# Attention phase start-up: initialising the constant and shift rows of the operand stacks, and the engine that does it

A Trainium2 kernel in raw Bass, reviewed for correctness before it was run.

## The reference

~~~python
import numpy as np
import jax
import jax.numpy as jnp
def _softmax(x, axis=-1):
    return jax.nn.softmax(x, axis=axis)
def _gelu(x):
    return jax.nn.gelu(x, approximate=True)
def _silu(x):
    return jax.nn.silu(x)
def _sigmoid(x):
    return jax.nn.sigmoid(x)
def _layernorm(x, axis=-1, eps=1e-05):
    m = jnp.mean(x, axis=axis, keepdims=True)
    v = jnp.var(x, axis=axis, keepdims=True)
    return (x - m) / jnp.sqrt(v + eps)
def _scatter_add(tgt, idx, src, axis=0):
    return tgt.at[idx].add(src)
def _segment_sum(src, seg, n):
    return jax.ops.segment_sum(src, seg, n)
kernel_name = 'mk_hybrid_d1_jaxref_r8_42939f'
def setup_inputs(seed: int=0):
    np.random.seed(seed)
    _w = jnp.asarray
    def _L0_attn_a_setup():
        import jax, jax.numpy as jnp
        import numpy as np
        import math
        B, T, D_IN, D_OUT = (2, 256, 512, 512)
        N_HEADS, N_KV = (32, 8)
        HEAD_DIM = D_OUT // N_HEADS
        GROUP_SIZE = N_HEADS // N_KV
        ROPE_BASE = 500000.0
        CTX = 256
        def _rope_tables(head_dim, base, seq_len):
            inv_freq = 1.0 / base ** (jnp.arange(0, head_dim, 2, dtype=jnp.float32) / head_dim)
            t = jnp.arange(seq_len, dtype=jnp.float32)
            freqs = jnp.einsum('i,j->ij', t, inv_freq)
            return (jnp.cos(freqs), jnp.sin(freqs))
        def _apply_rope(x, cos, sin):
            x1, x2 = jnp.split(x, 2, axis=-1)
            c = cos[None, None]
            s = sin[None, None]
            return jnp.concatenate([x1 * c - x2 * s, x1 * s + x2 * c], axis=-1)
        key = jax.random.key(seed)
        ks = jax.random.split(key, 5)
        scale = 0.02
        return {'x': jax.random.normal(ks[0], (B, T, D_IN), dtype=jnp.float32), 'Wq': jax.random.normal(ks[1], (D_IN, D_OUT), dtype=jnp.float32) * scale, 'Wk': jax.random.normal(ks[2], (D_IN, N_KV * HEAD_DIM), dtype=jnp.float32) * scale, 'Wv': jax.random.normal(ks[3], (D_IN, N_KV * HEAD_DIM), dtype=jnp.float32) * scale, 'Wo': jax.random.normal(ks[4], (D_OUT, D_OUT), dtype=jnp.float32) * scale}
    _L0_attn_a_in = _L0_attn_a_setup()
    def _L0_attn_b_setup():
        import jax, jax.numpy as jnp
        import numpy as np
        import math
        B, L, D, H = (32, 64, 512, 32)
        HD = D // H
        key = jax.random.key(seed)
        ks = jax.random.split(key, 9)
        s = 1.0 / math.sqrt(D)
        return {'x': jax.random.normal(ks[0], (B, L, D), jnp.float32), 'Wq': jax.random.normal(ks[1], (D, D), jnp.float32) * s, 'bq': jax.random.normal(ks[2], (D,), jnp.float32) * s, 'Wk': jax.random.normal(ks[3], (D, D), jnp.float32) * s, 'bk': jax.random.normal(ks[4], (D,), jnp.float32) * s, 'Wv': jax.random.normal(ks[5], (D, D), jnp.float32) * s, 'bv': jax.random.normal(ks[6], (D,), jnp.float32) * s, 'Wo': jax.random.normal(ks[7], (D, D), jnp.float32) * s, 'bo': jax.random.normal(ks[8], (D,), jnp.float32) * s}
    _L0_attn_b_in = _L0_attn_b_setup()
    def _L0_ffn_setup():
        import jax, jax.numpy as jnp
        import numpy as np
        H = 512
        I = 1376
        R = 32
        NLEV = 16
        Q_ZERO = 7.5
        Q_STEP = 0.005
        LR_SCALE = 0.02
        def _qlinear(x, q, scale, A, Bm):
            w = (q.astype(jnp.float32) - Q_ZERO) * (scale * Q_STEP)[:, None]
            y = jnp.einsum('bsh,oh->bso', x, w)
            return y + LR_SCALE * (x @ A @ Bm)
        key = jax.random.key(seed)
        ks = jax.random.split(key, 13)
        B, S = (2, 256)
        inp = {'x': jax.random.normal(ks[0], (B, S, H), jnp.float32), 'gate_q': jax.random.randint(ks[1], (I, H), 0, NLEV, jnp.int32), 'gate_scale': jax.random.uniform(ks[2], (I,), jnp.float32), 'gate_A': jax.random.normal(ks[3], (H, R), jnp.float32), 'gate_B': jax.random.normal(ks[4], (R, I), jnp.float32), 'up_q': jax.random.randint(ks[5], (I, H), 0, NLEV, jnp.int32), 'up_scale': jax.random.uniform(ks[6], (I,), jnp.float32), 'up_A': jax.random.normal(ks[7], (H, R), jnp.float32), 'up_B': jax.random.normal(ks[8], (R, I), jnp.float32), 'down_q': jax.random.randint(ks[9], (H, I), 0, NLEV, jnp.int32), 'down_scale': jax.random.uniform(ks[10], (H,), jnp.float32), 'down_A': jax.random.normal(ks[11], (I, R), jnp.float32), 'down_B': jax.random.normal(ks[12], (R, H), jnp.float32)}
        return inp
    _L0_ffn_in = _L0_ffn_setup()
    _d = {'L0_attn_a_x': _L0_attn_a_in['x'], 'L0_attn_a_Wq': _L0_attn_a_in['Wq'], 'L0_attn_a_Wk': _L0_attn_a_in['Wk'], 'L0_attn_a_Wv': _L0_attn_a_in['Wv'], 'L0_attn_a_Wo': _L0_attn_a_in['Wo'], 'L0_attn_b_Wq': _L0_attn_b_in['Wq'], 'L0_attn_b_bq': _L0_attn_b_in['bq'], 'L0_attn_b_Wk': _L0_attn_b_in['Wk'], 'L0_attn_b_bk': _L0_attn_b_in['bk'], 'L0_attn_b_Wv': _L0_attn_b_in['Wv'], 'L0_attn_b_bv': _L0_attn_b_in['bv'], 'L0_attn_b_Wo': _L0_attn_b_in['Wo'], 'L0_attn_b_bo': _L0_attn_b_in['bo'], 'L0_ffn_gate_q': _L0_ffn_in['gate_q'], 'L0_ffn_gate_scale': _L0_ffn_in['gate_scale'], 'L0_ffn_gate_A': _L0_ffn_in['gate_A'], 'L0_ffn_gate_B': _L0_ffn_in['gate_B'], 'L0_ffn_up_q': _L0_ffn_in['up_q'], 'L0_ffn_up_scale': _L0_ffn_in['up_scale'], 'L0_ffn_up_A': _L0_ffn_in['up_A'], 'L0_ffn_up_B': _L0_ffn_in['up_B'], 'L0_ffn_down_q': _L0_ffn_in['down_q'], 'L0_ffn_down_scale': _L0_ffn_in['down_scale'], 'L0_ffn_down_A': _L0_ffn_in['down_A'], 'L0_ffn_down_B': _L0_ffn_in['down_B']}
    _x0 = _d['L0_attn_a_x']
    _d['L0_attn_a_x'] = jax.random.normal(jax.random.fold_in(jax.random.key(seed), 1), (4, 512, 512), dtype=_x0.dtype)
    del _x0
    return _d
def reference(L0_attn_a_x, L0_attn_a_Wq, L0_attn_a_Wk, L0_attn_a_Wv, L0_attn_a_Wo, L0_attn_b_Wq, L0_attn_b_bq, L0_attn_b_Wk, L0_attn_b_bk, L0_attn_b_Wv, L0_attn_b_bv, L0_attn_b_Wo, L0_attn_b_bo, L0_ffn_gate_q, L0_ffn_gate_scale, L0_ffn_gate_A, L0_ffn_gate_B, L0_ffn_up_q, L0_ffn_up_scale, L0_ffn_up_A, L0_ffn_up_B, L0_ffn_down_q, L0_ffn_down_scale, L0_ffn_down_A, L0_ffn_down_B):
    def _L0_attn_a_ref(x, Wq, Wk, Wv, Wo):
        import jax, jax.numpy as jnp
        import numpy as np
        import math
        B, T, D_IN, D_OUT = (2, 256, 512, 512)
        N_HEADS, N_KV = (32, 8)
        HEAD_DIM = D_OUT // N_HEADS
        GROUP_SIZE = N_HEADS // N_KV
        ROPE_BASE = 500000.0
        CTX = 256
        def _rope_tables(head_dim, base, seq_len):
            inv_freq = 1.0 / base ** (jnp.arange(0, head_dim, 2, dtype=jnp.float32) / head_dim)
            t = jnp.arange(seq_len, dtype=jnp.float32)
            freqs = jnp.einsum('i,j->ij', t, inv_freq)
            return (jnp.cos(freqs), jnp.sin(freqs))
        def _apply_rope(x, cos, sin):
            x1, x2 = jnp.split(x, 2, axis=-1)
            c = cos[None, None]
            s = sin[None, None]
            return jnp.concatenate([x1 * c - x2 * s, x1 * s + x2 * c], axis=-1)
        b, t, _ = x.shape
        cos, sin = _rope_tables(HEAD_DIM, ROPE_BASE, t)
        q = (x @ Wq).reshape(b, t, N_HEADS, HEAD_DIM).transpose(0, 2, 1, 3)
        k = (x @ Wk).reshape(b, t, N_KV, HEAD_DIM).transpose(0, 2, 1, 3)
        v = (x @ Wv).reshape(b, t, N_KV, HEAD_DIM).transpose(0, 2, 1, 3)
        q = _apply_rope(q, cos, sin)
        k = _apply_rope(k, cos, sin)
        k_h = jnp.repeat(k, GROUP_SIZE, axis=1)
        v_h = jnp.repeat(v, GROUP_SIZE, axis=1)
        scores = jnp.einsum('bhqd,bhkd->bhqk', q, k_h) / math.sqrt(HEAD_DIM)
        causal = jnp.triu(jnp.ones((t, t), dtype=bool), k=1)
        scores = jnp.where(causal[None, None], jnp.finfo(scores.dtype).min, scores)
        attn = jax.nn.softmax(scores, axis=-1)
        ctx = jnp.einsum('bhqk,bhkd->bhqd', attn, v_h)
        ctx = ctx.transpose(0, 2, 1, 3).reshape(b, t, D_OUT)
        return ctx @ Wo
    def _L0_attn_b_ref(x, Wq, bq, Wk, bk, Wv, bv, Wo, bo):
        import jax, jax.numpy as jnp
        import numpy as np
        import math
        B, L, D, H = (32, 64, 512, 32)
        HD = D // H
        b, l, d = x.shape
        h, hd = (H, HD)
        q = (x @ Wq.T + bq).reshape(b, l, h, hd).transpose(0, 2, 1, 3)
        k = (x @ Wk.T + bk).reshape(b, l, h, hd).transpose(0, 2, 1, 3)
        v = (x @ Wv.T + bv).reshape(b, l, h, hd).transpose(0, 2, 1, 3)
        scores = jnp.einsum('bhqd,bhkd->bhqk', q, k) / math.sqrt(hd)
        causal = jnp.tril(jnp.ones((l, l), bool))
        scores = jnp.where(causal, scores, -jnp.inf)
        att = jax.nn.softmax(scores, axis=-1)
        out = jnp.einsum('bhqk,bhkd->bhqd', att, v)
        out = out.transpose(0, 2, 1, 3).reshape(b, l, d)
        return out @ Wo.T + bo
    def _L0_ffn_ref(x, gate_q, gate_scale, gate_A, gate_B, up_q, up_scale, up_A, up_B, down_q, down_scale, down_A, down_B):
        import jax, jax.numpy as jnp
        import numpy as np
        H = 512
        I = 1376
        R = 32
        NLEV = 16
        Q_ZERO = 7.5
        Q_STEP = 0.005
        LR_SCALE = 0.02
        def _qlinear(x, q, scale, A, Bm):
            w = (q.astype(jnp.float32) - Q_ZERO) * (scale * Q_STEP)[:, None]
            y = jnp.einsum('bsh,oh->bso', x, w)
            return y + LR_SCALE * (x @ A @ Bm)
        g = _qlinear(x, gate_q, gate_scale, gate_A, gate_B)
        u = _qlinear(x, up_q, up_scale, up_A, up_B)
        h = jax.nn.silu(g) * u
        return _qlinear(h, down_q, down_scale, down_A, down_B)
    x = L0_attn_a_x
    x = x + _L0_attn_a_ref(_layernorm(x, axis=-1), L0_attn_a_Wq, L0_attn_a_Wk, L0_attn_a_Wv, L0_attn_a_Wo)
    x = x + _L0_ffn_ref(_layernorm(x, axis=-1), L0_ffn_gate_q, L0_ffn_gate_scale, L0_ffn_gate_A, L0_ffn_gate_B, L0_ffn_up_q, L0_ffn_up_scale, L0_ffn_up_A, L0_ffn_up_B, L0_ffn_down_q, L0_ffn_down_scale, L0_ffn_down_A, L0_ffn_down_B)
    x = x + _L0_attn_b_ref(_layernorm(x, axis=-1), L0_attn_b_Wq, L0_attn_b_bq, L0_attn_b_Wk, L0_attn_b_bk, L0_attn_b_Wv, L0_attn_b_bv, L0_attn_b_Wo, L0_attn_b_bo)
    x = x + _L0_ffn_ref(_layernorm(x, axis=-1), L0_ffn_gate_q, L0_ffn_gate_scale, L0_ffn_gate_A, L0_ffn_gate_B, L0_ffn_up_q, L0_ffn_up_scale, L0_ffn_up_A, L0_ffn_up_B, L0_ffn_down_q, L0_ffn_down_scale, L0_ffn_down_A, L0_ffn_down_B)
    return x
_drawn_inputs = setup_inputs
def setup_inputs(seed=0):
    import zlib
    import numpy as np
    out = dict(_drawn_inputs(seed))
    spreads = {}
    factors = {'L0_attn_a_Wq': 6.932,
     'L0_attn_a_Wk': 6.897,
     'L0_attn_b_Wq': 3.859,
     'L0_attn_b_bq': 8.0,
     'L0_attn_b_Wk': 3.97,
     'L0_attn_b_bk': 64.0,
     'L0_attn_b_Wv': 3.346,
     'L0_attn_b_bv': 8.0,
     'L0_attn_b_Wo': 3.295,
     'L0_attn_b_bo': 23.005}
    for name, (base, spread) in spreads.items():
        noise = np.random.default_rng([zlib.crc32(name.encode()), seed]).standard_normal(out[name].shape)
        drawn = base * np.exp(spread * noise) if base else spread * noise
        out[name] = jnp.asarray(drawn.astype(out[name].dtype))
    for name, factor in factors.items():
        out[name] = (out[name] * factor).astype(out[name].dtype)
    return out
~~~

## The kernel before

This version passed the check below.

Parts that the change does not touch are left out, as marked.

~~~python
from contextlib import ExitStack
import numpy as np
import concourse.bass as bass
from concourse import mybir
F32 = mybir.dt.float32
F32R = mybir.dt.float32r
BF16 = mybir.dt.bfloat16
F16 = mybir.dt.float16
I32 = mybir.dt.int32
ALU = mybir.AluOpType
ACT = mybir.ActivationFunctionType
AX_X = mybir.AxisListType.X
P = 128
BATCH, T, D = 4, 512, 512
NT = T // P
KD = D // P
HEADS, HD = 32, 16
KV_GQA = 8
ROPE_BASE = 500000.0
INTER, RANK = 1376, 32
NI = -(-INTER // P)
LAST = INTER - (NI - 1) * P
Q_ZERO, Q_STEP, LR_SCALE = 7.5, 0.005, 0.02
EPS = 1e-5
PARTS = 6
STK = PARTS * HD
MAXROW = STK
ROWS = STK + 4
SHIFT = 36.0
VW = 50
MASKED = -1.0e30
PAIRS = HEADS // 2
PCOLS = 2 * (512 + 384 + 256 + 128)
# ... lines 34 to 38 left out
class Phase:
    def __init__(self, nc):
        self.nc, self.held, self.stack = nc, [], ExitStack()
    def semaphore(self, name):
        self.held.append(self.stack.enter_context(self.nc.semaphore(name)))
# ... lines 44 to 54 left out
class Ring:
    def __init__(self, ctx, phase, nc, name, uses, slots, columns):
        self.slots = slots
        self.psum = ctx.enter_context(nc.psum_tensor(f"{name}_ring", [P, slots, columns], F32))
        self.place = {u: (i % slots, i // slots) for i, u in enumerate(uses)}
        count = [len(range(s, len(uses), slots)) for s in range(slots)]
        self.filled = [Signal(phase.semaphore(f"{name}_psum{s}_filled"), count[s])
                       for s in range(self.slots)]
        self.freed = [Signal(phase.semaphore(f"{name}_psum{s}_freed"), count[s], 1)
# ... lines 64 to 82 left out
def constants(ctx, nc):
    identf = ctx.enter_context(nc.sbuf_tensor("identf", [P, P], F32))
    identb = ctx.enter_context(nc.sbuf_tensor("identb", [P, P], BF16))
    mask_qk = ctx.enter_context(nc.sbuf_tensor("mask_qk", [P, P], BF16))
    mask_kq = ctx.enter_context(nc.sbuf_tensor("mask_kq", [P, P], BF16))
    made = ctx.enter_context(nc.semaphore("constants_cleared"))
# ... lines 89 to 104 left out
class Norm:
    def __init__(self, ctx, phase, nc, name, identf, x_dram):
        sb = lambda n, s, d: ctx.enter_context(nc.sbuf_tensor(f"{name}_{n}", s, d))
        sem = lambda n: phase.semaphore(f"{name}_{n}")
# ... lines 109 to 171 left out
class Timetable:
    SUB = 5
# ... lines 174 to 205 left out
class Banks:
    def __init__(self, phase, name, psum, n, table):
        self.psum, self.n, self.filled, self.freed, self.places, self.base = psum, n, [], [], {}, {}
        self.filled = [phase.semaphore(f"{name}_task_bank{i}_filled") for i in range(n)]
        self.freed = [phase.semaphore(f"{name}_task_bank{i}_freed") for i in range(n)]
# ... lines 211 to 244 left out
def attention(nc, phase, name, consts, x_dram, y_dram, w_dram, kv_heads, units, plan, head,
# ... lines 246 to 249 left out
    HU, KU = HEADS // units, kv_heads // units
    NQ, NKV = HU * HD, KU * HD
    NU = NQ + 2 * NKV
    OO = units * NU
    WN = OO + D
    NST = HU + KU
    TPARTS = -(-NST // 8)
    STEPS = PAIRS // units
    SUB = Timetable.SUB
    EW = 512
    NPF = 5
    table = Timetable(units, plan, head, TPARTS)
    HI, LO = 0, 1
    SLOT_HI, SLOT_MID, Q_LO, K_LO = 2, 3, 5, 1
    with ExitStack() as ctx:
        sb = lambda n, s, d: ctx.enter_context(nc.sbuf_tensor(f"{name}_{n}", s, d))
        sem = lambda n: phase.semaphore(f"{name}_{n}")
        scores = ctx.enter_context(nc.psum_tensor(f"{name}_scores", [P, 3, EW], F32))
        maxima = ctx.enter_context(nc.psum_tensor(f"{name}_maxima", [P, 2, EW], F32))
        av = ctx.enter_context(nc.psum_tensor(f"{name}_av", [P, EW], F32))
        banks = Banks(phase, name, ctx.enter_context(nc.psum_tensor(f"{name}_tasks", [P, 2, 512], F32)),
                      2, table)
        x = sb("x", [P, NT, D], F32)
        res = sb("res", [P, 2, D], F32)
        xt = sb("xt", [P, 2, KD, T], F32R)
        ct = sb("ct", [P, 2, KD, T], F32R)
        cx = sb("ctx", [P, NT, D], F32)
        w = sb("w", [P, 2, KD, WN], F32R)
        stacks = sb("stacks", [ROWS, 2, NST, T], BF16)
        v = sb("v", [P, 2, NT, KU, VW], BF16)
        staged = sb("staged", [P, NT, NST, PARTS, HD], BF16)
        rest = sb("rest", [P, 2, NU], F32)
        stats = sb("stats", [P, NT, 6], F32)
        mv = sb("mv", [P, NT, 2], F32)
        var = sb("var", [P, NT], F32)
        rstd = sb("rstd", [P, NT], F32)
        power = sb("power", [P, 1], F32)
        nmax = sb("nmax", [P, 2, NT, 2], F32)
        nrest = sb("nrest", [P, 2, NT, 2], F32)
        nparts = sb("nparts", [P, 2, NT, 2, 4], BF16)
        osum = sb("osum", [P, 8, HD], F32)
        rden = sb("rden", [P, 2, 8], F32)
        region = sb("region", [P, NPF * EW + 2 * PCOLS], F32)
        pf = region[:, 0:NPF * EW].rearrange("p (i n) -> p i n", i=NPF)
        ph = region[:, NPF * EW:NPF * EW + PCOLS].bitcast(F16).rearrange("p (i n) -> p i n", i=2)
        pl = region[:, NPF * EW + PCOLS:].bitcast(F16).rearrange("p (i n) -> p i n", i=2)
        wraw = region[:, 0:2 * WN].rearrange("p (i n) -> p i n", i=2)
        if rope:
            trig = sb("trig", [P, NT, 2, HD], F32)
            turned = sb("turned", [P, 2, NQ + NKV], F32)
        if biased:
            biasraw, biashi = region[:, 2 * WN:2 * WN + D], region[:, 2 * WN + D:2 * WN + 2 * D]
            selraw = region[:, 2 * WN + 2 * D:2 * WN + 2 * D + (units + 1) * P + 1]
            bias = sb("bias", [P, D], F32R)
            sel = sb("sel", [P, units + 1, P], F32R)
        w_loaded = [sem(f"w{i}_loaded") for i in range(2)]
        w_hi_made, w_lo_made = sem("w_hi_made"), sem("w_lo_made")
        extra_loaded, extra_hi, extra_made = sem("extra_loaded"), sem("extra_hi"), sem("extra_made")
        ones_set, shift_set, bias_cleared = sem("ones_set"), sem("shift_set"), sem("bias_cleared")
        UT = units * NT
        x_loaded = [Signal(sem(f"x{t}_loaded"), 16) for t in range(NT)]
        res_loaded = [Signal(sem(f"res{i}_loaded"), 32) for i in range(2)]
        stored = [Signal(sem(f"y{i}_stored"), 32, 16) for i in range(2)]
        stats_made = Signal(sem("stats_made"), NT)
        stats_seen = sem("stats_seen")
        aggregated = Signal(sem("aggregated"), NT)
        var_made = Signal(sem("var_made"), NT)
        rstd_made = Signal(sem("rstd_made"), NT)
        normed = Signal(sem("normed"), NT)
        xhi_made = Signal(sem("xhi_made"), NT)
        chi_made = Signal(sem("chi_made"), NT)
        rope_products = Signal(sem("rope_products"), UT)
        roped = Signal(sem("roped"), UT)
        qk_hi = Signal(sem("qk_hi"), UT)
        v_hi = Signal(sem("v_hi"), UT)
        qk_rest = Signal(sem("qk_rest"), UT)
        mid_made = Signal(sem("mid_made"), UT)
        low_made = Signal(sem("low_made"), UT, 2)
        replicated = Signal(sem("replicated"), UT)
        nmax_chain = Signal(sem("nmax_chain"), 3 * PAIRS)
        nmax_split = Signal(sem("nmax_split"), PAIRS)
        SB = [2, 2, 1]
        scores_filled = [Signal(sem(f"scores{i}_filled"), SB[i] * PAIRS) for i in range(3)]
        scores_freed = [Signal(sem(f"scores{i}_freed"), SB[i] * PAIRS, 1) for i in range(3)]
        MB = [3, 3]
        maxima_filled = [Signal(sem(f"maxima{i}_filled"), MB[i] * PAIRS) for i in range(2)]
        maxima_freed = [Signal(sem(f"maxima{i}_freed"), MB[i] * PAIRS, 1) for i in range(2)]
        plo_made = Signal(sem("plo_made"), SUB * PAIRS, NPF)
        av_made = Signal(sem("av_made"), PAIRS, 2)
        av_read = Signal(sem("av_read"), PAIRS, 3)
        rows_filled = Signal(sem("rows_filled"), PAIRS)
        rows_made = Signal(sem("rows_made"), PAIRS)
        ctx_made = Signal(sem("ctx_made"), PAIRS, 1)
        def split_cols(ap):
            return ap.rearrange("p (h d) -> p h d", d=HD)
        def unit(s):
            return s // STEPS
        def heads(s, i):
            h = 2 * (s % STEPS) + i
            return h, HU + h // rep, h // rep
        def stack_out(copy, eng, where, u, t, p):
            n = min(8, NST - 8 * p)
            src = banks.read(eng, where, ("T", u, t, p)).bitcast(BF16)[0:STK, 0:n * P]
            copy(stacks[0:STK, u % 2, 8 * p:8 * p + n, t * P:(t + 1) * P],
                 src.rearrange("p (h t) -> p h t", t=P)).then_inc(banks.is_free(where, ("T", u, t, p)), 1)
        if rope:
            MAXIMA_AT = ((1, ()), (1, ()), (2, (0, 1)), (2, (2, 3)), (2, (4, 5)))
        else:
            MAXIMA_AT = ((1, (4, 5)), (1, ()), (2, ()), (2, (0, 1)), (2, (2, 3)))
        FIRST = sum(len(ks) for ahead, ks in MAXIMA_AT if ahead == 2)
        TRANSPOSE_AT, ROWS_AT, VALUES_AT, FINISH_AT = 2, 3, 4, 0
        def following(region, b, s, ahead):
            if s + ahead < PAIRS:
                return b, s + ahead
            return (b + 1, s + ahead - PAIRS) if region is table.body else None
        def preceding(region, b, s, back):
            if s >= back:
                return b, s - back
            return (b - 1, s - back + PAIRS) if region is table.body else None
        block = ctx.enter_context(nc.Block())
        def whole(eng, part):
            part(table.head, ("head", 0), 0)
            with eng.Fori(0, BATCH - 1) as b:
                part(table.body, ("body", b), b)
            part(table.tail, ("tail", 0), BATCH - 1)
        @block.sync
        def _(sp):
            for i in range(2):
                sp.sem_inc(stored[i].sem, 16)
            for t in range(NT):
                sp.dma_start(x[:, t, :], x_dram[0, t]).then_inc(x_loaded[t].sem, 16)
            for f in range(KD):
                if f >= 2:
                    sp.wait_ge(w_lo_made, f - 1)
                sp.dma_start(wraw[:, f % 2, :], w_dram[:, f, :]).then_inc(w_loaded[f % 2], 16)
            if rope:
                sp.dma_start(trig[:].rearrange("p t a d -> p (t a d)"), rope_dram).then_inc(extra_loaded, 16)
            if biased:
                sp.wait_ge(bias_cleared, 1)
                sp.dma_start(biasraw[0:2 * (units + 1), :], bias_dram).then_inc(extra_loaded, 16)
                sp.dma_start(selraw, biassel_dram).then_inc(extra_loaded, 16)
            def next_tokens(b):
                for t in range(NT):
                    sp.wait_ge(xhi_made.sem, xhi_made.at(b, t + 1))
                    sp.dma_start(x[:, t, :], x_dram[b + 1, t]).then_inc(x_loaded[t].sem, 16)
            def residual(where, b):
                def load(t):
                    sp.wait_ge(stored[t % 2].sem, stored[t % 2].at(b, 16 * (t // 2)))
                    sp.dma_start(res[:, t % 2, :], x_dram[b, t]).then_inc(res_loaded[t % 2].sem, 16)
                load(0)
                load(1)
                for t in range(NT):
                    banks.emptied(sp, where, ("O", 0, t, 0))
                    sp.dma_start(y_dram[b, t], res[:, t % 2, :]).then_inc(stored[t % 2].sem, 16)
                    if t + 2 < NT:
                        load(t + 2)
            with sp.Fori(0, BATCH - 1) as b:
                next_tokens(b)
                residual(("body", b), b)
            residual(("tail", 0), BATCH - 1)
            for i in range(2):
                sp.wait_ge(stored[i].sem, stored[i].at(BATCH, 0))
        @block.gpsimd
        def _(pool):
            ones_rows = slice(MAXROW, ROWS)
            pool.memset(stacks[ones_rows, :, HU:NST, :], 1.0).then_inc(ones_set, 1)
            pool.wait_ge(ones_set, 1)
            pool.memset(v[:, :, :, :, 3 * HD:3 * HD + 1], 1.0).then_inc(ones_set, 1)
            pool.wait_ge(ones_set, 2)
            def part(region, where, b0):
                for pos, step in enumerate(region[0]):
                    for _, bb, _, t in table.started(region, pos + 2, 0, "X"):
                        pool.wait_ge(var_made.sem, var_made.at(b0 + bb, t + 1))
                        pool.tensor_tensor(rstd[:, t:t + 1], var[:, t:t + 1], power[:], ALU.pow)\
                            .then_inc(rstd_made.sem, 1)
                    for _, bb, u, t in table.started(region, pos, 3 if rope else 2, "P"):
                        k = u * NT + t
                        r = rest[:, k % 2, :]
                        pool.wait_ge(mid_made.sem, mid_made.at(b0 + bb, k + 1))
                        pool.tensor_tensor(staged[:, t, 0:HU, Q_LO, :], split_cols(r[:, 0:NQ]),
                                           staged[:, t, 0:HU, SLOT_MID, :], ALU.subtract)
                        pool.tensor_tensor(staged[:, t, HU:NST, K_LO, :], split_cols(r[:, NQ:NQ + NKV]),
                                           staged[:, t, HU:NST, SLOT_MID, :], ALU.subtract)
                        pool.tensor_tensor(v[:, u % 2, t, :, 2 * HD:3 * HD], split_cols(r[:, NQ + NKV:NU]),
                                           v[:, u % 2, t, :, HD:2 * HD], ALU.subtract)\
                            .then_inc(low_made.sem, 1)
                    if step is not None:
                        bs, s, i = step
                        b = b0 + bs
                        n = SUB * s + i
                        cols = slice(i * EW, (i + 1) * EW)
                        sbk, nth = i % 3, SB[i % 3] * s + i // 3
                        pool.wait_ge(scores_freed[sbk].sem, scores_freed[sbk].at(b, nth + 1))
                        pool.tensor_tensor(pl[:, s % 2, cols], pf[:, n % NPF, :], ph[:, s % 2, cols],
                                           ALU.subtract).then_inc(plo_made.sem, 1)
            whole(pool, part)
        @block.scalar
        def _(act):
            for sems in (banks.freed, [f.sem for f in scores_freed + maxima_freed]):
                for one in sems:
                    act.sem_inc(one, 1)
            act.sem_inc(av_read.sem, 3)
            act.sem_inc(ctx_made.sem, 1)
            act.sem_inc(low_made.sem, 2)
            act.sem_inc(plo_made.sem, NPF)
            act.sem_inc(av_made.sem, 2)
            for f in range(KD):
                act.wait_ge(w_loaded[f % 2], 16 * (f // 2 + 1))
                act.copy(w[:, HI, f, :], wraw[:, f % 2, :]).then_inc(w_hi_made, 1)
            if biased:
                act.wait_ge(extra_loaded, 32)
                act.copy(biashi.bitcast(F32R), biasraw)
                act.copy(sel[:].rearrange("p a n -> p (a n)"), selraw[:, 0:(units + 1) * P])\
                   .then_inc(extra_hi, 1)
                act.wait_ge(extra_made, 1)
            act.wait_ge(w_lo_made, KD)
            def part(region, where, b0):
                for pos, step in enumerate(region[0]):
                    for _, u, t, p in table.turned(region, pos, 1):
                        if p % 2 == 1:
                            stack_out(act.copy, act, where, u, t, p)
                    for kind, bb, _, t in table.started(region, pos, 1, "X", "C"):
                        src = banks.read(act, where, (kind, 0, t, 0)).rearrange("p (f t) -> p f t", f=KD)
                        dst, made = (xt, xhi_made) if kind == "X" else (ct, chi_made)
                        act.copy(dst[:, HI, :, t * P:(t + 1) * P], src).then_inc(made.sem, 1)
                    for _, bb, u, t in table.started(region, pos, 1, "P"):
                        psum = banks.read(act, where, ("P", u, t, 0))
                        if not rope:
                            act.copy(staged[:, t, :, SLOT_HI, :], split_cols(psum[:, 0:NQ + NKV]))\
                               .then_inc(qk_hi.sem, 1)
                        act.copy(v[:, u % 2, t, :, 0:HD], split_cols(psum[:, NQ + NKV:NU]))\
                           .then_inc(v_hi.sem, 1)
                    if rope:
                        for _, bb, u, t in table.started(region, pos, 2, "P"):
                            k = u * NT + t
                            act.wait_ge(roped.sem, roped.at(b0 + bb, k + 1))
                            act.copy(staged[:, t, :, SLOT_HI, :], split_cols(rest[:, k % 2, 0:NQ + NKV]))\
                               .then_inc(qk_hi.sem, 1)
                    for _, bb, u, t in table.started(region, pos, 3 if rope else 2, "P"):
                        k = u * NT + t
                        act.wait_ge(qk_rest.sem, qk_rest.at(b0 + bb, k + 1))
                        act.copy(staged[:, t, :, SLOT_MID, :], split_cols(rest[:, k % 2, 0:NQ + NKV]))
                        banks.emptied(act, where, ("P", u, t, 0))
                        act.copy(v[:, u % 2, t, :, HD:2 * HD], split_cols(rest[:, k % 2, NQ + NKV:NU]))\
                           .then_inc(mid_made.sem, 1)
                    if step is not None:
                        bs, s, i = step
                        b = b0 + bs
                        n = SUB * s + i
                        sbk, nth = i % 3, SB[i % 3] * s + i // 3
                        cols = slice(i * EW, (i + 1) * EW)
                        act.wait_ge(plo_made.sem, plo_made.at(b, n + 1 - NPF))
                        act.wait_ge(scores_filled[sbk].sem, scores_filled[sbk].at(b, nth + 1))
                        act.activation(pf[:, n % NPF, :], scores[:, sbk, :], ACT.Exp, scale=0.25)
                        if i == 0:
                            act.wait_ge(av_made.sem, av_made.at(b, s - 1))
                        act.activation(ph[:, s % 2, cols], scores[:, sbk, :], ACT.Exp, scale=0.25)\
                           .then_inc(scores_freed[sbk].sem, 1)
            whole(act, part)
        @block.vector
        def _(dve):
            dve.memset(power[:], -0.5)
            if biased:
                dve.memset(biasraw, 0.0).then_inc(bias_cleared, 1)
            dve.memset(stacks[MAXROW:ROWS, :, 0:HU, :], SHIFT).then_inc(shift_set, 1)
            for f in range(KD):
                dve.wait_ge(w_hi_made, f + 1)
                dve.tensor_tensor(w[:, LO, f, :], wraw[:, f % 2, :], w[:, HI, f, :].bitcast(F32),
                                  ALU.subtract).then_inc(w_lo_made, 1)
            if biased:
                dve.wait_ge(extra_hi, 1)
                dve.scalar_tensor_tensor(out=bias[:], in0=biashi, scalar=selraw[:, (units + 1) * P:],
                                         in1=biasraw, op0=ALU.mult, op1=ALU.add).then_inc(extra_made, 1)
            if rope:
                dve.wait_ge(extra_loaded, 16)
            def statistics(b, t):
                dve.wait_ge(x_loaded[t].sem, x_loaded[t].at(b, 16))
                dve.bn_stats(stats[:, t, :], x[:, t, :]).then_inc(stats_made.sem, 1)
                dve.wait_ge(stats_made.sem, stats_made.at(b, t + 1))
                dve.sem_inc(stats_seen, 1)
                dve.bn_aggr(mv[:, t, :], stats[:, t, :]).then_inc(aggregated.sem, 1)
                dve.wait_ge(aggregated.sem, aggregated.at(b, t + 1))
                dve.tensor_scalar(var[:, t:t + 1], mv[:, t, 1:2], EPS, None, ALU.add)\
                   .then_inc(var_made.sem, 1)
            def normalise(b, t):
                dve.wait_ge(rstd_made.sem, rstd_made.at(b, t + 1))
                dve.tensor_scalar(x[:, t, :], x[:, t, :], mv[:, t, 0:1], rstd[:, t:t + 1],
                                  ALU.subtract, ALU.mult).then_inc(normed.sem, 1)
            def rotate(where, b, u, t):
                k, n = u * NT + t, NST
                q = banks.read(dve, where, ("P", u, t, 0))[:, 0:NQ + NKV]
                q = q.rearrange("p (h a d) -> p h a d", a=2, d=HD // 2)
                shape = [P, n, HD // 2]
                ta = turned[:, 0, :].rearrange("p (h a d) -> p h a d", a=2, d=HD // 2)
                tb = turned[:, 1, :].rearrange("p (h a d) -> p h a d", a=2, d=HD // 2)
                dve.wait_ge(low_made.sem, low_made.at(b, k - 1))
                for a in range(2):
                    half = slice(a * HD // 2, (a + 1) * HD // 2)
                    dve.tensor_tensor(ta[:, :, a, :], q[:, :, a, :],
                                      trig[:, t, 0:1, half].broadcast_to(shape), ALU.mult)
                    last = dve.tensor_tensor(tb[:, :, a, :], q[:, :, 1 - a, :],
                                             trig[:, t, 1:2, half].broadcast_to(shape), ALU.mult)
                last.then_inc(rope_products.sem, 1)
                dve.wait_ge(rope_products.sem, rope_products.at(b, k + 1))
                dve.tensor_tensor(rest[:, k % 2, 0:NQ + NKV], turned[:, 0, :], turned[:, 1, :],
                                  ALU.add).then_inc(roped.sem, 1)
            def remainder(where, b, u, t):
                k = u * NT + t
                dst = rest[:, k % 2, 0:NQ + NKV]
                if rope:
                    src = dst
                else:
                    src = banks.read(dve, where, ("P", u, t, 0))[:, 0:NQ + NKV]
                    dve.wait_ge(low_made.sem, low_made.at(b, k - 1))
                dve.wait_ge(qk_hi.sem, qk_hi.at(b, k + 1))
                dve.tensor_tensor(split_cols(dst), split_cols(src), staged[:, t, :, SLOT_HI, :],
                                  ALU.subtract).then_inc(qk_rest.sem, 1)
            def value_remainder(where, b, u, t):
                k = u * NT + t
                src = banks.read(dve, where, ("P", u, t, 0))[:, NQ + NKV:NU]
                dve.tensor_tensor(split_cols(rest[:, k % 2, NQ + NKV:NU]), split_cols(src),
                                  v[:, u % 2, t, :, 0:HD], ALU.subtract)\
                   .then_inc(banks.is_free(where, ("P", u, t, 0)), 1)
            def replicate(b, u, t):
                k = u * NT + t
                dve.wait_ge(mid_made.sem, mid_made.at(b, k + 1))
                st = staged[:, t]
                hi, mid = st[:, :, SLOT_HI:SLOT_HI + 1, :], st[:, :, SLOT_MID, :]
                dve.tensor_copy(st[:, 0:HU, 0:2, :], hi[:, 0:HU].broadcast_to([P, HU, 2, HD]))
                dve.tensor_copy(st[:, 0:HU, 4, :], mid[:, 0:HU])
                dve.tensor_copy(st[:, HU:NST, 4:6, :], hi[:, HU:NST].broadcast_to([P, KU, 2, HD]))
                dve.tensor_copy(st[:, HU:NST, 0, :], mid[:, HU:NST]).then_inc(replicated.sem, 1)
            def reduce_max(b, s, k):
                mb, nth = k % 2, MB[k % 2] * s + k // 2
                dve.wait_ge(maxima_filled[mb].sem, maxima_filled[mb].at(b, nth + 1))
                nm, h, src = nmax[:, s % 2], k % 2, maxima[:, mb, :]
                if k < 2:
                    dve.tensor_reduce(nm[:, 0, h:h + 1], src[:, 0:P], AX_X, ALU.max, negate=True)
                    last = dve.tensor_reduce(nm[:, 1, h:h + 1], src[:, P:3 * P], AX_X, ALU.max, negate=True)
                else:
                    qt = 1 + k // 2
                    last = dve.tensor_reduce(nm[:, qt, h:h + 1], src[:, 0:(qt + 1) * P], AX_X, ALU.max,
                                             negate=True)
                last.then_inc(maxima_freed[mb].sem, 1)
            def split_max(b, s):
                nm, nr, np_ = nmax[:, s % 2], nrest[:, s % 2], nparts[:, s % 2]
                dve.wait_ge(maxima_freed[1].sem, maxima_freed[1].at(b, MB[1] * (s + 1)))
                dve.tensor_copy(np_[:, :, :, 0], nm).then_inc(nmax_chain.sem, 1)
                dve.wait_ge(nmax_chain.sem, nmax_chain.at(b, 3 * s + 1))
                dve.tensor_tensor(nr, nm, np_[:, :, :, 0], ALU.subtract).then_inc(nmax_chain.sem, 1)
                dve.wait_ge(nmax_chain.sem, nmax_chain.at(b, 3 * s + 2))
                dve.tensor_copy(np_[:, :, :, 1], nr).then_inc(nmax_chain.sem, 1)
                dve.wait_ge(nmax_chain.sem, nmax_chain.at(b, 3 * s + 3))
                dve.tensor_tensor(np_[:, :, :, 2], nr, np_[:, :, :, 1], ALU.subtract)\
                   .then_inc(nmax_split.sem, 1)
            def max_rows(b, s):
                dve.wait_ge(rows_filled.sem, rows_filled.at(b, s + 1))
                src = av[MAXROW:MAXROW + 3, :].bitcast(BF16)
                h, _, _ = heads(s, 0)
                dve.tensor_copy(stacks[MAXROW:MAXROW + 3, unit(s) % 2, h:h + 2, :],
                                src.rearrange("p (h t) -> p h t", t=T)).then_inc(rows_made.sem, 1)
            def finish(b, s):
                dve.wait_ge(av_made.sem, av_made.at(b, s + 1))
                dve.wait_ge(ctx_made.sem, ctx_made.at(b, s))
                a = av[:, 0:8 * VW].rearrange("p (g c) -> p g c", c=VW)
                dve.tensor_reduce(osum[:], a[:, :, 0:3 * HD].rearrange("p g (s d) -> p g d s", s=3),
                                  AX_X, ALU.add)
                dve.reciprocal(rden[:, s % 2, :], a[:, :, 3 * HD]).then_inc(av_read.sem, 1)
                dve.wait_ge(av_read.sem, av_read.at(b, s + 1))
                dst = cx[:, :, 2 * s * HD:(2 * s + 2) * HD].rearrange("p t (h d) -> p t h d", d=HD)
                src = osum[:].rearrange("p (t h) d -> p t h d", h=2)
                rd = rden[:, s % 2, :].rearrange("p (t h) -> p t h", h=2).unsqueeze(3)\
                    .broadcast_to([P, NT, 2, HD])
                dve.tensor_tensor(dst, src, rd, ALU.mult).then_inc(ctx_made.sem, 1)
            def part(region, where, b0):
                for pos, step in enumerate(region[0]):
                    if step is not None:
                        bs, s, i = step
                        b = b0 + bs
                        if i == ROWS_AT and (after := following(region, b, s, 1)) is not None:
                            max_rows(*after)
                        ahead, ks = MAXIMA_AT[i]
                        if (after := following(region, b, s, ahead)) is not None:
                            for k in ks:
                                reduce_max(*after, k)
                                if k == 5:
                                    split_max(*after)
                        if i == FINISH_AT and (before := preceding(region, b, s, 2)) is not None:
                            finish(*before)
                    for _, u, t, p in table.turned(region, pos, 1):
                        if p % 2 == 0:
                            stack_out(dve.tensor_copy, dve, where, u, t, p)
                    for _, bb, _, t in table.started(region, pos + 3, 0, "X"):
                        statistics(b0 + bb, t)
                    for _, bb, _, t in table.started(region, pos + 1, 0, "X"):
                        normalise(b0 + bb, t)
                    for kind, bb, _, t in table.started(region, pos, 1, "X", "C"):
                        src = banks.read(dve, where, (kind, 0, t, 0)).rearrange("p (f t) -> p f t", f=KD)
                        dst, made = (xt, xhi_made) if kind == "X" else (ct, chi_made)
                        dve.wait_ge(made.sem, made.at(b0 + bb, t + 1))
                        tok = slice(t * P, (t + 1) * P)
                        dve.tensor_tensor(dst[:, LO, :, tok], src, dst[:, HI, :, tok].bitcast(F32),
                                          ALU.subtract).then_inc(banks.is_free(where, (kind, 0, t, 0)), 1)
                    for _, bb, _, t in table.started(region, pos, 1, "O"):
                        y = banks.read(dve, where, ("O", 0, t, 0))
                        dve.wait_ge(res_loaded[t % 2].sem, res_loaded[t % 2].at(b0 + bb, 16 * (t // 2 + 1)))
                        dve.tensor_tensor(res[:, t % 2, :], y, res[:, t % 2, :], ALU.add)\
                           .then_inc(banks.is_free(where, ("O", 0, t, 0)), 1)
                    for _, bb, u, t in table.started(region, pos, 1, "P"):
                        dve.wait_ge(v_hi.sem, v_hi.at(b0 + bb, u * NT + t + 1))
                        if rope:
                            rotate(where, b0 + bb, u, t)
                        else:
                            remainder(where, b0 + bb, u, t)
                        value_remainder(where, b0 + bb, u, t)
                    if rope:
                        for _, bb, u, t in table.started(region, pos, 2, "P"):
                            remainder(where, b0 + bb, u, t)
                    for _, bb, u, t in table.started(region, pos, 3 if rope else 2, "P"):
                        replicate(b0 + bb, u, t)
                    if step is None:
                        if region is table.head and region[0][pos + 1] is not None:
                            for k in range(6):
                                reduce_max(0, 0, k)
                            split_max(0, 0)
# ... lines 675 to 684 left out
        def _(pe):
            THREE = ((HI, HI), (LO, HI), (HI, LO))
            pe.wait_ge(ones_set, 2)
            pe.wait_ge(shift_set, 1)
            def project(out, src, t, c0, n, bias_row):
                tok = slice(t * P, (t + 1) * P)
# ... lines 691 to 698 left out
            def max_scores(b, s, k):
                mb, nth = k % 2, MB[k % 2] * s + k // 2
                pe.wait_ge(maxima_freed[mb].sem, maxima_freed[mb].at(b, nth))
                st, (h, hk, _) = stacks[:, unit(s) % 2], heads(s, k % 2)
                for qt in ((0, 1) if k < 2 else (1 + k // 2,)):
                    n, at = (qt + 1) * P, P if qt == 1 else 0
# ... lines 705 to 707 left out
            def max_transposes(b, s):
                pe.wait_ge(av_read.sem, av_read.at(b, s - 2))
                pe.wait_ge(nmax_split.sem, nmax_split.at(b, s + 1))
                out = av[MAXROW:MAXROW + 3, :].bitcast(BF16)
                for i in range(2):
                    for qt in range(NT):
# ... lines 714 to 716 left out
            def exp_scores(b, s, i):
                sbk, nth = i % 3, SB[i % 3] * s + i // 3
                pe.wait_ge(scores_freed[sbk].sem, scores_freed[sbk].at(b, nth))
                if i == 0:
                    pe.wait_ge(rows_made.sem, rows_made.at(b, s + 1))
                st = stacks[:, unit(s) % 2]
                for kb, hh, at in (((0, 0, 0),), ((0, 1, 0),), ((1, 0, 0), (3, 0, 384)),
                                   ((1, 1, 0), (3, 1, 384)), ((2, 0, 0), (2, 1, 256)))[i]:
# ... lines 725 to 813 left out
def ffn(nc, phase, name, consts, x_dram, y_dram, gate_dram, up_dram, down_dram, scales_dram, dscale_dram, xa_dram,
# ... lines 815 to 820 left out
    HI, LO = 0, 1
    RAWS = 3
    with ExitStack() as ctx:
        sb = lambda n, s, d: ctx.enter_context(nc.sbuf_tensor(f"{name}_{n}", s, d))
        sem = lambda n: phase.semaphore(f"{name}_{n}")
# ... lines 826 to 873 left out
        X_LO = (1, 2, 1)
        B_LO = (2, 1, 2)
        STATS_AT, NORMALISE_AT = 1, 6
# ... lines 877 to 1071 left out
        def _(pe):
            THREE = ((HI, HI), (LO, HI), (HI, LO))
# ... lines 1074 to 1132 left out
def program(nc, d):
    with ExitStack() as ctx:
        mid = [nc.dram_tensor(f"mid{i}", (BATCH, NT, P, D), F32, kind="Internal").ap() for i in range(3)]
# ... lines 1136 to 1152 left out
UNITS_A, UNITS_B = 2, 4
OUTPUT = [(j, "C", -1, 0, t) for t, j in enumerate((5, 6, 7, 8))]
PLAN_A = timed(
# ... lines 1156 to 1162 left out
PLAN_B = timed(
# ... lines 1164 to 1171 left out
HEAD_A = HEAD_B = timed(
# ... lines 1173 to 1176 left out
def kernel(**inputs):
# ... lines 1178 to 1222 left out
    for key, v in arrays.items():
        v = np.ascontiguousarray(v)
        feed[f"in_{key}"] = v
        d[key] = nc.dram_tensor(f"in_{key}", v.shape, mybir.dt.from_np(v.dtype), kind="ExternalInput").ap()
    d["y"] = nc.dram_tensor("out_y", (BATCH, NT, P, D), F32, kind="ExternalOutput").ap()
# ... lines 1228 to 1231 left out
~~~

## The change

The four extra rows of the query stacks are filled with SHIFT before any score matmul runs: three are later overwritten with the negated row maxima and the fourth stays as the constant. This version fills them from GpSimd, next to the other one-time fills of the stacks and of the ones column of `v`. The vector engine then starts directly on the weight remainders. The same `shift_set` semaphore announces the fill to TensorE.

~~~diff
--- before.py
+++ after.py
@@ -415,8 +415,10 @@
             pool.memset(stacks[ones_rows, :, HU:NST, :], 1.0).then_inc(ones_set, 1)
             pool.wait_ge(ones_set, 1)
             pool.memset(v[:, :, :, :, 3 * HD:3 * HD + 1], 1.0).then_inc(ones_set, 1)
             pool.wait_ge(ones_set, 2)
+            pool.memset(stacks[ones_rows, :, 0:HU, :], SHIFT).then_inc(shift_set, 1)
+            pool.wait_ge(shift_set, 1)
             def part(region, where, b0):
                 for pos, step in enumerate(region[0]):
                     for _, bb, _, t in table.started(region, pos + 2, 0, "X"):
                         pool.wait_ge(var_made.sem, var_made.at(b0 + bb, t + 1))
@@ -510,9 +512,8 @@
         def _(dve):
             dve.memset(power[:], -0.5)
             if biased:
                 dve.memset(biasraw, 0.0).then_inc(bias_cleared, 1)
-            dve.memset(stacks[MAXROW:ROWS, :, 0:HU, :], SHIFT).then_inc(shift_set, 1)
             for f in range(KD):
                 dve.wait_ge(w_hi_made, f + 1)
                 dve.tensor_tensor(w[:, LO, f, :], wraw[:, f % 2, :], w[:, HI, f, :].bitcast(F32),
                                   ALU.subtract).then_inc(w_lo_made, 1)
~~~

## The check

The check is the build for the chip, then a run in the instruction-level simulator with its race detector on. The run must end, and the outputs must be finite and agree with the reference within bounds. The ways it can end:

A. it passes
B. a data race: two accesses to the same memory (SBUF, PSUM or DRAM) that nothing orders, a PSUM bank conflict among them
C. a semaphore race: a wait that different increments can meet, or an increment or clear that is not ordered with a wait and can change what the wait sees
D. deadlock or hang: instructions wait on each other for ever, whether the build finds the cycle, the simulator stops, or the run times out
E. NaN or inf turns up in an output or on the way
F. wrong values: finite, but they differ from the reference by more than the check allows
G. a read of memory that was never written or still holds another tile's data, or an access out of bounds
H. the build refuses the kernel: no space, an operand or instruction that the hardware rules do not allow, or a check of the builder such as low-precision accumulation
I. the chip stops the program with an error

## The review, before the run

The change moves one memset and its increment from the vector queue to the end of the GpSimd prologue and adds a GpSimd wait on it. The bytes written are identical, since `ones_rows` is `slice(MAXROW, ROWS)`, rows 96 to 99. What changes is ordering, so each access to those bytes is traced.

**Fill against the later vector writes (least trusted place).** `max_rows` writes `stacks[MAXROW:MAXROW + 3, unit(s) % 2, h:h + 2, :]` from the vector engine, inside the filled region. Before, both writes sat in one queue. The order must come from semaphores.
- `max_rows` first executes `dve.wait_ge(rows_filled.sem, rows_filled.at(b, s + 1))`. `rows_filled` is declared with no initial credit and no prologue `sem_inc` touches it, so even the first trip needs a real increment.
- It announces that `max_transposes` has filled `av[MAXROW:MAXROW + 3, :]`, which is TensorE work. The incrementing line is not shown.
- TensorE begins with `pe.wait_ge(shift_set, 1)`, ahead of all its matmuls.
- The chain is therefore GpSimd memset, `shift_set`, TensorE, `rows_filled`, vector write. The kernel already relies on such two-hop orders: the reload of `x` waits on ScalarE's `xhi_made`, while TensorE is the reader.

**Fill against TensorE reads.** `exp_scores` and `max_scores` read `stacks` only after that same initial wait. Row 99 is never written again and keeps 36.0. Rows 96 to 98 are read by the exp matmuls after `pe.wait_ge(rows_made.sem, ...)`.

**Fill against other stack writers.** `stack_out`, on ScalarE and VectorE, writes `stacks[0:STK, ...]`, rows 0 to 95, so it is disjoint. The first GpSimd memset covers heads `HU:NST` and the new one `0:HU`, also disjoint. No later GpSimd instruction touches `stacks`, so the rule in the Trainium skill's "GPSIMD Engine Reference" about Pool instructions reading another core's partitions does not arise.

**Semaphore counts.** `shift_set` gets exactly one increment per phase, outside the batch loop, and both waits ask for 1. The vector increment is removed, so no second increment can satisfy either wait. `ones_set` still reaches 2 through two ordered increments. `ones_set` was already waited on by both GpSimd and TensorE, so two waiters on one semaphore is an accepted pattern here.

**Deadlock.** The GpSimd prologue waits only on its own memsets: `ones_set` 1, `ones_set` 2, `shift_set` 1. It needs no other engine. TensorE is released after a finite prologue, and VectorE and ScalarE weight splitting does not depend on it.

**What the vector engine loses.** `power` is still written first on that queue. GpSimd reads it only after `var_made`, which the vector engine increments much later. `bias_cleared` still comes from the `biasraw` memset, whose place does not move. Nothing waited on vector progress through the removed memset except `shift_set`.

**Operand rules.** GpSimd already memsets bf16 in SBUF on partitions 96 to 99 of this tensor. With 2 units HU is 16, giving 2 blocks of 16·512 = 8192 elements. With 4 units HU is 8, giving blocks of 4096. The pattern has the same form as the accepted ones fill, and no PSUM is involved.

**Phase reuse.** The second attention phase reuses SBUF that earlier phases held. GpSimd already wrote the neighbouring heads of the same tensor at the start of the phase, so it needs the same protection at the phase boundary as before. That code is not shown and is the main residue of doubt.

**Numerics.** 36.0 is exact in bf16, and the values are unchanged. The cost is a longer GpSimd prologue, about 16384 elements per partition in the first attention. That affects time only.

Chances: A 94%, B 3%, C 0.8%, D 0.7%, E 0.2%, F 0.4%, G 0.3%, H 0.5%, I 0.1%.

Forecast: A

## The result

The version passed the check.

## An earlier try

An earlier version of this change failed with a data race:

~~~text
RaceCondition: Serialization hazard (Pool instruction with Q7 core 0 writing SBUF partitions 96-111 then Pool instruction with Q7 core 6 writing SBUF partitions 96-111): the earlier instruction is Pool instruction #16 and engine Pool is only synchronized with Pool instructions through #15 when the current instruction issues; two Q7 cores both reading, or both writing, the same 16 SBUF partitions at the same time can corrupt data and hang the Pool engine (seen on trn2 hardware). Make the Pool engine wait for the earlier instruction's completion before it issues the current one.
Earlier instruction:
I-212 :  PL Memset wait:S[aa_ones_set]>=2 out=[dt.bfloat16@aa_stacks_set+1966080:[[20480, 4], [10240, 2], [1, 8192]]] mode=Const constant=16912  update:S[aa_shift_set]++1
Current instruction:
I-214 :  PL TensorTensor wait:S[aa_var_made]>=1 out=[dt.float32@aa_rstd_set:[[4, 128], [1, 1]]] in=[dt.float32@aa_var_set:[[4, 128], [1, 1]], dt.float32@aa_power_set:[[1, 128], [1, 1]]] op=AluOpType.pow  update:S[aa_rstd_made]++1
~~~

From that version to this one:

~~~diff
--- before.py
+++ after.py
@@ -411,18 +411,19 @@
                 sp.wait_ge(stored[i].sem, stored[i].at(BATCH, 0))
         @block.gpsimd
         def _(pool):
             ones_rows = slice(MAXROW, ROWS)
             pool.memset(stacks[ones_rows, :, HU:NST, :], 1.0).then_inc(ones_set, 1)
             pool.wait_ge(ones_set, 1)
             pool.memset(v[:, :, :, :, 3 * HD:3 * HD + 1], 1.0).then_inc(ones_set, 1)
             pool.wait_ge(ones_set, 2)
             pool.memset(stacks[ones_rows, :, 0:HU, :], SHIFT).then_inc(shift_set, 1)
+            pool.wait_ge(shift_set, 1)
             def part(region, where, b0):
                 for pos, step in enumerate(region[0]):
                     for _, bb, _, t in table.started(region, pos + 2, 0, "X"):
                         pool.wait_ge(var_made.sem, var_made.at(b0 + bb, t + 1))
                         pool.tensor_tensor(rstd[:, t:t + 1], var[:, t:t + 1], power[:], ALU.pow)\
                             .then_inc(rstd_made.sem, 1)
                     for _, bb, u, t in table.started(region, pos, 3 if rope else 2, "P"):
                         k = u * NT + t
                         r = rest[:, k % 2, :]
~~~

## Which parts matter

Each of these was run through the same check:

- the change without its part at lines 419 to 419 (from `def part(region, where, b0):`) of the kernel before: deadlocked ("DeadlockException: Deadlock detected! / simulate(): machine quiescent with 29 timeline(s) still parked — deadlock: /   core 0 I-2020: parked on SemWait { wait: SyncWait { sync_type: semaphore, id: 101, ant_name: Some("aa_task_bank0_filled"), wait_mode: sem_ge_imm, wait_value: Some(1), wait_reg: None }, receive_overhead_ns: 11 }")
- the change without its part at lines 514 to 514 (from `dve.memset(stacks[MAXROW:ROWS, :, 0:HU, :], SHIFT).then_inc(shift_set,`) of the kernel before: failed with a data race ("RaceCondition: Single-core race (core 0) / WRITE(aa_stacks) without proper synchronization with prior op WRITE(aa_stacks) which is DVE instruction #2, but this WRITE is only synchronized with DVE instructions through #0. / Prior Instruction I-1978 : DVE Memset out=[dt.bfloat16@aa_stacks_set+1966080:[[20480, 4], [10240, 2], [1, 8192]]] mode=Const constant=16912  update:S[aa_shift_set]++1")

## Why

The move rests on a chain through two semaphores and TensorE. It also needs one wait between instructions on GpSimd's own queue.

**The GpSimd fill against the next GpSimd instruction.** This is the riskiest place, and the earlier try decides it. That try had the same fill without `pool.wait_ge(shift_set, 1)`. It failed on the Memset writing `aa_stacks` against the TensorTensor writing `aa_rstd`.

The two instructions share no bytes; the hazard is over partitions. The tool reports "Q7 core 0 writing SBUF partitions 96-111 then Pool instruction with Q7 core 6 writing SBUF partitions 96-111". The fill covers four partitions from 96 (`[[20480, 4], ...]`), and the tool attributes it to core 0. The `rstd` write covers 128 partitions (`[[4, 128], [1, 1]]`), and there core 6 writes 96 to 111. The wait carried by the TensorTensor, `S[aa_var_made]>=1`, says nothing about the fill, so Pool was synchronised only through instruction #15 while the fill was #16. The added wait makes GpSimd hold until the fill has completed, and that line is the only difference between the failing and the passing version.

The two older waits have the same shape. `pool.wait_ge(ones_set, 1)` stands between a fill of rows 96 to 99 and the 128-partition fill of `v`. `pool.wait_ge(ones_set, 2)` stands between the `v` fill and the new fill. Removing either was not run.

**One writer for the SHIFT rows.** With the vector memset left in place beside the new one, the run failed: "WRITE(aa_stacks) without proper synchronization with prior op WRITE(aa_stacks) which is DVE instruction #2". The prior memset has the same access pattern as the GpSimd fill. Nothing in the GpSimd prologue waits for the vector engine, so equal values did not excuse the pair. The second increment of `shift_set` would also let either fill release a wait for 1, but the failure that the run reported is the data race.

**The increment has to move with the fill.** With the vector memset removed and the GpSimd lines left out, the run deadlocked. In code order, TensorE passes `pe.wait_ge(ones_set, 2)` and then stands at `pe.wait_ge(shift_set, 1)`, ahead of every matmul. The holder would be the instruction that increments `shift_set`, and in that version none of the printed lines does. The one parked wait in the message, on `aa_task_bank0_filled`, fits a reader further down that needs TensorE's first task. The message prints one of 29 parked timelines and does not name TensorE's own.

**The fill against `max_rows`.** The vector engine later overwrites rows 96 to 98. Now the chain is fill, `shift_set`, TensorE, `rows_filled`, then `dve.wait_ge(rows_filled.sem, rows_filled.at(b, s + 1))`. `rows_filled` starts without credit, so its first trip needs a real increment. The race detector accepted the chain. The line that increments `rows_filled` is left out above, and no run weakened this chain.

**Values.** The slice and constant are the same. The tool shows constant=16912 for the fill on both engines, which is 36.0 in bfloat16.

**Not settled.** The code that orders one phase's first writes after the previous phase's last reads of the same SBUF is not printed. The pass covers it without explaining it.

## On a chip

No chip run is shown. That two Q7 cores writing the same 16 partitions can corrupt data and hang Pool rests on the tool message, which says it was seen on trn2 hardware. That a wait on the completion semaphore cures it rests on that message and on the Trainium skill's "GPSIMD Engine Reference", where a write counts as complete only once its data has landed in SBUF.

## The review in hindsight

The forecast was right. It rested mainly on the chain from the fill through `shift_set`, TensorE and `rows_filled` to `max_rows`, together with the count of one increment against waits for 1.

There is a real flaw on the GpSimd queue. The review says: "No later GpSimd instruction touches `stacks`, so the rule in the Trainium skill's "GPSIMD Engine Reference" about Pool instructions reading another core's partitions does not arise." For the rule it names, about reading what another core wrote, that holds. But the review stopped there and did not consider two cores writing the same group of partitions, which needs no shared tensor. The earlier try failed between `aa_stacks` and `aa_rstd`, whose writes share no bytes and meet in the group of partitions 96 to 111.

The review gives the added `pool.wait_ge(shift_set, 1)` no purpose, and nothing in its reasoning would have faulted the version without it. The clue was in the code: after each of its two older fills the GpSimd prologue waits for the completion of its own memset, and each of those waits separates a four-partition fill or a full-height fill from the next GpSimd instruction.

The least-trusted label went to the vector write in `max_rows`, which no run shown broke.

## What to carry to other kernels

When an instruction moves to GpSimd, compare its partition range with those of the GpSimd instructions before and after it, even if they touch different tensors. In the run above, a four-partition memset followed by a 128-partition operation needed a wait on the memset's completion semaphore between them. When an initialising write changes engine, move its semaphore increment with it and delete the old write: leaving out the new one deadlocked, and keeping both raced although the values were equal.
